# A change to a kernel

A Trainium2 kernel in raw Bass. Each change is traced through the code before it is run; then its result is given, and at the end why.

## The inputs

From the reference program:

~~~python
kernel_name = 'mk_gnn_preln_d2_gnn_r64_81c540'
~~~

The reference program's inputs, by name, type and shape:

~~~text
x: float32 [50000, 128]
src: int32 [12500]
dst: int32 [12500]
edge_attr_128: float32 [12500, 128]
L0_gnn_W_msg: float32 [256, 128]
L0_gnn_b_msg: float32 [128]
L0_gnn_W_upd: float32 [256, 128]
L0_gnn_b_upd: float32 [128]
L0_gnn_gamma: float32 [128]
L0_gnn_beta: float32 [128]
L1_gnn_Wemb: float32 [128, 128]
L1_gnn_Wq: float32 [3, 128, 128]
L1_gnn_bq: float32 [3, 128]
L1_gnn_Wk: float32 [3, 128, 128]
L1_gnn_bk: float32 [3, 128]
L1_gnn_Wv: float32 [3, 128, 128]
L1_gnn_bv: float32 [3, 128]
L1_gnn_Wo: float32 [3, 128, 128]
L1_gnn_bo: float32 [3, 128]
L1_gnn_ln1_g: float32 [3, 128]
L1_gnn_ln1_b: float32 [3, 128]
L1_gnn_W1: float32 [3, 128, 256]
L1_gnn_b1: float32 [3, 256]
L1_gnn_W2: float32 [3, 256, 128]
L1_gnn_b2: float32 [3, 128]
L1_gnn_ln2_g: float32 [3, 128]
L1_gnn_ln2_b: float32 [3, 128]
~~~

## The kernel

This version passes the check below. Parts that the changes do not touch are left out, as marked.

~~~python
from contextlib import ExitStack
import concourse.bass as bass
from concourse import mybir
F32 = mybir.dt.float32
BF16 = mybir.dt.bfloat16
F16 = mybir.dt.float16
I32 = mybir.dt.int32
ALU = mybir.AluOpType
ACT = mybir.ActivationFunctionType
P = 128
R = 4
TILE = P * R
# ... lines 13 to 18 stand in the diff
LAG = 12
PIECES = 5
# ... lines 21 to 38 left out
def build(nc, x, src, dst, edge_attr, W_msg, b_msg, W_upd, b_upd, gamma, beta, Wemb, Wq, bq, Wk, bk,
          Wv, bv, Wo, bo, ln1_g, ln1_b, W1, b1, W2, b2, ln2_g, ln2_b, out):
    N, E, L = x.shape[0], src.shape[0], Wq.shape[0]
    HD = P // HEADS
    NT = -(-N // TILE)
    NROWS = NT * TILE
    TAIL = (N - (NT - 1) * TILE) // R
    EC = -(-E // TILE)
    EROWS = EC * TILE
    T = EROWS // P
    EP = E // T
    assert NT <= 4 * EC and (EC < 10 or 4 * (EC - 1) <= NT)
    PIECE = EROWS // PIECES
    assert EC % PIECES == 0 and N % R == 0 and N < NROWS and E % T == 0 and EC % 2 == 1 and NROWS <= P * LOW
    h_tab = nc.dram_tensor("h_tab", (NROWS + EROWS, P), F32, kind="Internal").ap()
    h1_tab = nc.dram_tensor("h1_tab", (NROWS + EROWS, P), F32, kind="Internal").ap()
    h2_tab = nc.dram_tensor("h2_tab", (NROWS + EROWS, P), F32, kind="Internal").ap()
# ... lines 56 to 67 stand in the diff
            return stack.enter_context(nc.sbuf_tensor(name, shape, dt))
        def sem(name):
            return ctx.enter_context(nc.semaphore(name))
        ps = ctx.enter_context(nc.psum_tensor("ps", [P, 8, 512], F32))
        ident = sb("ident", [P, P])
        ones = sb("ones", [P, 512])
        head_sum = sb("head_sum", [P, P])
        before = sb("before", [P, P])
        earlier = sb("earlier", [P, P])
# ... lines 77 to 86 left out
        gamma_row = sb("gamma_row", [P, P])
# ... lines 88 to 93 stand in the diff
        b_mean = sb("b_mean", [P, 2])
        const_loaded = sem("const_loaded")
        pool_passed = sem("pool_passed")
# ... lines 97 to 108 left out
        table_added = sem("table_added")
# ... lines 110 to 119 stand in the diff
        dst_col_ready = sem("dst_col_ready")
        dst_line_out = sem("dst_line_out")
        dst_line_in = sem("dst_line_in")
        tables_ready = sem("tables_ready")
        wide_made = sem("wide_made")
# ... lines 125 to 132 stand in the diff
        gathered = [sem(f"gathered{i}") for i in range(4)]
        scattered = [sem(f"scattered{i}") for i in range(4)]
        u = named("u", ["stats", "std", "rstd", "shift", "normed", "turned", "turned_copy", "based", "proj", "stats2",
# ... lines 136 to 144 left out
        resolved_rows = sem("resolved_rows")
# ... lines 146 to 149 left out
        with ExitStack() as sort_ctx:
            def st(name, shape, dt=F32):
                return sb(name, shape, dt, sort_ctx)
            low_hot = st("low_hot", [P, T, LOW], BF16)
            high_hot = st("high_hot", [P, T, P], BF16)
# ... lines 155 to 161 stand in the diff
            low_c = st("low_c", [P, T])
            payload = st("payload", [P, T, 4], I32)
# ... lines 164 to 185 stand in the diff
        g2_rows = sb("g2_rows", [P, L, P])
# ... lines 187 to 189 left out
        src_idx = sb("src_idx", [P, EC, R], I32)
        dst_idx = sb("dst_idx", [P, EC, R], I32)
# ... lines 192 to 194 left out
        src_place = sb("src_place", [P, EC, R], I32)
        dst_place = sb("dst_place", [P, EC, R], I32)
        def ring(name, depth, shape, stack, dt=F32):
            return [sb(f"{name}{i}", shape, dt, stack) for i in range(depth)]
        with ExitStack() as update_ctx:
# ... lines 200 to 202 left out
            x_based = ring("x_based", 5, wide_shape, update_ctx)
            x_T = ring("x_T", 3, line, update_ctx)
            x_sum = ring("x_sum", 3, wide_shape, update_ctx)
# ... lines 206 to 238 stand in the diff
        n_T = ring("n_T", 4, [P, 512], ctx)
# ... lines 240 to 259 left out
        flat = lambda t: t[:, :, :].rearrange("p j f -> p (j f)")
        wide = lambda row: row.unsqueeze(1).to_broadcast([P, R, P])
        bank = lambda n: ps[:, n, :]
# ... lines 263 to 270 left out
        def wait_alone(eng, s, value, passed):
            eng.wait_ge(s, value)
            eng.sem_inc(passed, 1)
# ... lines 274 to 290 left out
        U_LAG = 5
        FOLD_AT = EC - 3
        u_place = {key: r for r, key in enumerate(u_order)}
        m_begun = {u_place["slot", c] - U_LAG: c for c in range(EC)}
# ... lines 295 to 300 stand in the diff
            return 16 * sum(1 for w in range(q, r, 8) if u_order[w][0] == "node")
# ... lines 302 to 315 left out
        def _(sp):
# ... lines 317 to 331 left out
            def load_x(v):
                t = u_tile(v)
                if t and t[1] == "node":
                    r, _, n = t
                    if r >= 8:
                        sp.wait_ge(u["stats"], r - 7)
                    if r >= 12:
                        sp.wait_ge(u["result"], r - 11)
                    if n == NT - 1:
                        rows = x[(NT - 1) * TILE:N, :].rearrange("(p j) f -> p (j f)", j=R)
# ... lines 342 to 373 stand in the diff
                    r, kind, n = t
                    sp.wait_ge(u["result"], r + 1)
                    sp.dma_start(rows_of(x1_tab, kind, n), flat(x_out[r % 4])).then_inc(n_stored[r % 4], 16)
# ... lines 377 to 383 left out
            sp.dma_start(map_tab.rearrange("(p j) w -> p (j w)", p=P), map_i[:, :]).then_inc(map_made, 16)
# ... lines 385 to 387 left out
                         sorted_tab.rearrange("(c p j) w -> p c (j w)", p=P, j=R)).then_inc(sorted_loaded, 16)
# ... lines 389 to 407 stand in the diff
            for l in range(L):
                weights.append((w2[:, l, :, :], W2[l].rearrange("(c k) f -> k c f", k=P)))
                weights.append((g2_rows[:, l, :], ln2_g[l].partition_broadcast(P)))
# ... lines 411 to 416 left out
            def load_rows(v):
                t = tile_of(v)
                if t and t[1] == "dense":
# ... lines 420 to 429 left out
                        sp.wait_ge(h_landed[w % 4], h_stores(w + 1, w % 4))
# ... lines 431 to 440 stand in the diff
                store_h(v - 12)
# ... lines 442 to 519 left out
        def _(pool):
            made = [0]
            def step(ins):
                made[0] += 1
                ins.then_inc(consts_step, 1)
                pool.wait_ge(consts_step, made[0])
# ... lines 526 to 539 left out
            step(pool.affine_select(out=hs, in_=hs, compare_op=ALU.is_ge, fill=0.0, base=0,
                                    pattern=[[-HD, HEADS], [0, HD]], channel_multiplier=1))
            step(pool.affine_select(out=hs, in_=hs, compare_op=ALU.is_ge, fill=0.0, base=HD - 1,
                                    pattern=[[HD, HEADS], [0, HD]], channel_multiplier=-1))
# ... lines 544 to 569 stand in the diff
            def gather_edges(v, part):
                c = m_begun.get(v)
                if c is None:
                    return
                j = part
                if part == 0:
                    if c == 0:
                        wait_alone(pool, dst_col_ready, 3, pool_passed)
                    if c >= 3:
                        wait_alone(pool, m["normed"], c - 2, pool_passed)
                        wait_alone(pool, m["turned"], c - 2, pool_passed)
                for tab, idx, rows in ((x, src_idx, m_src), (edge_attr, edge_idx, m_edge)):
                    pool.indirect_dma_start(
                        out=rows[c % 3][:, j, :], out_offset=None, in_=tab[:, :],
                        in_offset=bass.IndirectOffsetOnAxis(ap=idx[:, c, j:j + 1], axis=0)).then_inc(gathered[c % 4], 16)
# ... lines 585 to 594 left out
            def add_beta(v):
                t = u_tile(v)
                if t:
                    r, kind, n = t
                    wait_alone(pool, u["normed"], r + 1, pool_passed)
                    if r >= 5:
                        wait_alone(pool, u["summed"], r - 4, pool_passed)
# ... lines 602 to 624 stand in the diff
                t = chunk_of(v)
# ... lines 626 to 629 left out
                if part == 0:
                    if k >= 3:
                        wait_alone(pool, a["turned"], k - 2, pool_passed)
                    if k >= 5:
                        wait_alone(pool, a["update"], k - 4, pool_passed)
                    if c == 0 and l:
# ... lines 636 to 642 stand in the diff
                dst_at = dst_place[:, c, j:j + 1]
                for at, rows in ((src_at, src_ring[k % 3]), (dst_at, dst_ring[k % 5])):
                    pool.indirect_dma_start(
                        out=rows[:, j, :], out_offset=None, in_=tabs[l][:, :],
                        in_offset=bass.IndirectOffsetOnAxis(ap=at, axis=0)).then_inc(gathered[q], 16)
            def rescale(v):
                t = tile_of(v)
                if t:
                    r, kind, l, n = t
                    q = r % 4
                    wait_alone(pool, f["normed2"], r + 1, pool_passed)
                    pool.tensor_tensor(out=n_scaled[q][:, :, :], in0=n_norm2[q][:, :, :], in1=wide(g2_rows[:, l, :]),
                                       op=ALU.mult).then_inc(f["scaled"], 1)
                    wait_alone(pool, f["scaled"], r + 1, pool_passed)
                    if r >= 4:
                        wait_alone(pool, n_stored[q], stores_before(r, q), pool_passed)
                    ins = pool.tensor_tensor(out=n_out[q][:, :, :], in0=n_scaled[q][:, :, :],
# ... lines 660 to 668 stand in the diff
                q = c % 4
                wait_alone(pool, n_loaded[q], loads_before(STEPS, q) + 16 * (c // 4 + 1), pool_passed)
# ... lines 671 to 676 left out
        def _(pe):
# ... lines 678 to 681 left out
            def one(t3, t):
                return t3[:, t, :] if isinstance(t, int) else \
                    t3[:, bass.ds(t, 1), :].rearrange("p a f -> p (a f)")
# ... lines 685 to 697 left out
            pe.transpose(ps[:, 7, 0:L * NV + 1], vec_rows[0:L * NV + 1, :],
                         ident[0:L * NV + 1, 0:L * NV + 1]).then_inc(columns_made, 1)
# ... lines 700 to 719 stand in the diff
                    r, kind, n = t
                    pe.wait_ge(u["normed"], r + 1)
                    if r:
                        pe.wait_ge(u["turned_copy"], r)
                    for j in range(R):
                        tr = pe.transpose(blocks(0)[:, j, :], x_norm[r % 4][:, j, :], ident[:, :])
                    tr.then_inc(u["turned"], 1)
            def turn_message(v):
                c = m_begun.get(v)
                if c is not None:
# ... lines 730 to 735 stand in the diff
                        pe.transpose(by_row(bank(5), j), m_norm[c % 2][:, j, :], ident[:, :])
                    for j in range(R):
                        tr = pe.transpose(by_row(bank(6), j), m_edge[c % 3][:, j, :], ident[:, :])
                    tr.then_inc(m["turned"], 1)
# ... lines 740 to 758 left out
            def project_message(v):
                c = m_begun.get(v)
                if c is not None:
                    pe.wait_ge(m["turned_copy"], c + 1)
                    pe.matmul(bank(5), w_msg[:, 0, :], m_aT[c % 2][:, :], start=True, stop=False)
                    pe.matmul(bank(5), w_msg[:, 1, :], m_bT[c % 2][:, :], start=False, stop=True
                              ).then_inc(m["proj"], 1)
            def embed(v):
# ... lines 767 to 776 stand in the diff
                                       start=False, stop=j == R - 1, skip_group_check=True)
                    mm.then_inc(u["proj3"], 1)
            def turn_x1(v):
                t = u_tile(v)
                if t:
# ... lines 782 to 785 left out
# ... lines 786 to 791 stand in the diff
                    for l in range(L):
                        for n, (w, b) in enumerate(((wq[:, l, :], VO), (wk[:, l, :], VO), (wv[:, l, :], VO),
                                                    (w1[:, l, 0:P], VF2), (w1[:, l, P:2 * P], VF2))):
                            at = 2 * (5 * l + n)
# ... lines 796 to 799 left out
            for v in range(U_STEPS + U_DRAIN):
                turn_x(v - 3)
                turn_message(v - 3)
# ... lines 803 to 808 stand in the diff
# ... lines 809 to 917 left out
        def _(act):
            def copy_table(t, q):
                act.wait_ge(table_added, t + 1)
# ... lines 921 to 931 stand in the diff
                    r, kind, n = t
                    act.wait_ge(u["stats" + key], r + 1)
                    act.activation(sd[r % 4][:, :], bn[r % 4][:, :, 2], ACT.Sqrt, bias=eps[:, 0:1], scale=1.0 / P
                                   ).then_inc(u["std" + key], 1)
# ... lines 936 to 996 left out
            def keep_h(v):
                t = u_tile(v)
                if t:
                    r, kind, n = t
# ... lines 1001 to 1007 stand in the diff
                keep_x(v - 3)
                deviation_of(v - 5, "2", x_bn2, x_sd2)
# ... lines 1010 to 1104 left out
        def _(dve):
            prepared = [0]
            def prep(ins):
                prepared[0] += 1
                ins.then_inc(sort_prep, 1)
                dve.wait_ge(sort_prep, prepared[0])
            dve.wait_ge(consts_made, 2)
            dve.wait_ge(edges_loaded, 32)
            prep(dve.tensor_scalar(part_i[:, :], dst_i[:, :], LOW - 1, None, ALU.bitwise_and))
# ... lines 1114 to 1121 stand in the diff
            prep(dve.tensor_copy(payload[:, :, 1], src_i[:, :]))
            prep(dve.tensor_scalar(payload[:, :, 2], num_i[:, :], float(E - 1), None, ALU.min))
            prep(dve.tensor_copy(payload[:, :, 3], num_i[:, :]))
            def one(t3, t):
                return t3[:, t, :] if isinstance(t, int) else \
                    t3[:, bass.ds(t, 1), :].rearrange("p a f -> p (a f)")
            def col(t2, t):
                return t2[:, t:t + 1] if isinstance(t, int) else t2[:, bass.ds(t, 1)]
# ... lines 1130 to 1154 left out
            dve.wait_ge(base_step, 8)
# ... lines 1156 to 1205 stand in the diff
            dve.tensor_copy(dst_idx[:, :, :], sorted_col(0)).then_inc(dst_col_ready, 1)
            dve.tensor_copy(src_idx[:, :, :], sorted_col(1))
# ... lines 1208 to 1239 left out
            def same_of(c):
                return same[:, c * TILE:(c + 1) * TILE]
            def begin(c, t, q):
                return 0.0 if c == 0 else t[1 - q][:, 511:512]
# ... lines 1244 to 1308 left out
            def message_statistics(v):
                c = m_begun.get(v)
                if c is not None:
                    dve.wait_ge(gathered[c % 4], 128 * (c // 4 + 1))
# ... lines 1313 to 1328 stand in the diff
                    q = c % 2
                    dve.wait_ge(m["std"], c + 1)
                    dve.reciprocal(m_rs[q][:, :], m_sd[q][:, :]).then_inc(m["rstd"], 1)
                    dve.wait_ge(m["rstd"], c + 1)
# ... lines 1333 to 1338 left out
            def fold_rows(v):
# ... lines 1340 to 1346 left out
                for l in range(L):
# ... lines 1348 to 1350 left out
                    ins = dve.tensor_tensor(folded[:, l, 5:6], names[:, VB1:VB1 + 1, l], names[:, VF2:VF2 + 1, l],
# ... lines 1352 to 1362 stand in the diff
                    q = c % 2
                    dve.wait_ge(m["value"], c + 1)
                    if c:
                        dve.wait_ge(m["sums"], c)
# ... lines 1367 to 1370 left out
            def average(v):
                c = m_begun.get(v)
                if c is not None:
# ... lines 1374 to 1378 left out
                    dve.tensor_tensor(m_mean[q][:, :], m_sum[q][:, :], m_share[q][:, :], ALU.mult
                                      ).then_inc(m["mean"], 1)
            for v in range(U_STEPS + U_DRAIN):
                build_same(v)
                statistics_y(v - 5)
# ... lines 1384 to 1392 stand in the diff
                scale_y(v - 5)
# ... lines 1394 to 1565 left out
~~~

## The check

Each version is built for the chip and then run in the instruction-level simulator with its race detector on. The run must end, and the outputs must be finite and agree with the reference within bounds. A version can fail by a data race, a semaphore race, a deadlock, NaN or inf, wrong values, a read of memory that it has not written, or a refusal by the build. The simulator fills memory that was never written with NaN and refuses most reads of bytes that still belong to an earlier tile.

## Change 1, to the kernel above

~~~diff
--- before.py
+++ after.py
@@ -13,6 +13,7 @@
 LOW = 512
 EPS = 1e-5
 SKIP = 1 << 20
+FAR = 1 << 20
 FIRST = 12
 HEADS = 8
 GROUP = 3
@@ -56,12 +57,12 @@
     final_tab = nc.dram_tensor("final_tab", (EROWS, P), F32, kind="Internal").ap()
     den_tab = nc.dram_tensor("den_tab", (L * EC, HEADS, TILE), F32, kind="Internal").ap()
     inv_tab = nc.dram_tensor("inv_tab", (L * EC, HEADS, TILE), F32, kind="Internal").ap()
-    count_tab = nc.dram_tensor("count_tab", (EC, TILE), F32, kind="Internal").ap()
-    share_tab = nc.dram_tensor("share_tab", (EC, TILE), F32, kind="Internal").ap()
+    share_line = nc.dram_tensor("share_line", (EROWS,), F32, kind="Internal").ap()
+    place_line = nc.dram_tensor("place_line", (EROWS,), I32, kind="Internal").ap()
     map_tab = nc.dram_tensor("map_tab", (P * LOW, 1), I32, kind="Internal").ap()
     x1_tab = nc.dram_tensor("x1_tab", (NROWS + EROWS, P), F32, kind="Internal").ap()
     sorted_tab = nc.dram_tensor("sorted_tab", (EROWS, 4), I32, kind="Internal").ap()
-    dst_line = nc.dram_tensor("dst_line", (EROWS + R,), I32, kind="Internal").ap()
+    dst_line = nc.dram_tensor("dst_line", (EROWS + 2 * R,), I32, kind="Internal").ap()
     ctx = ExitStack()
     with ctx:
         def sb(name, shape, dt=F32, stack=ctx):
@@ -88,6 +89,7 @@
         beta_row = sb("beta_row", [P, P])
         bo0_row = sb("bo0_row", [P, P])
         ending = sb("ending", [P, R], I32)
+        num_i = sb("num_i", [P, T], I32)
         w_upc = sb("w_upc", [P, 2, P])
         means = sb("means", [P, 2, 3])
         b_stats = sb("b_stats", [P, 6])
@@ -110,10 +112,9 @@
         row_hot = sem("row_hot")
         rank_ready = sem("rank_ready")
         looked_up = sem("looked_up")
-        in_range_ready = sem("in_range_ready")
+        row_turned = sem("row_turned")
         found_ready = sem("found_ready")
         place_ready = sem("place_ready")
-        payload_copied = sem("payload_copied")
         sorted_out = [sem(f"sorted_out{i}") for i in range(4)]
         sorted_done = sem("sorted_done")
         sorted_loaded = sem("sorted_loaded")
@@ -125,8 +126,13 @@
         centered = sem("centered")
         def named(k, names):
             return {n: sem(f"{k}_{n}") for n in names}
-        m = named("m", ["stats", "std", "rstd", "normed", "turned", "turned_copy", "proj", "value", "den", "den_out",
-                        "den_in", "recip", "inv_out", "inv_in", "sums", "mean"])
+        m = named("m", ["stats", "std", "rstd", "normed", "turned", "turned_copy", "proj", "value", "inv_in", "sums",
+                        "mean"])
+        line_in = sem("line_in")
+        line_step = sem("line_step")
+        line_turned = sem("line_turned")
+        line_out = sem("line_out")
+        place_loaded = sem("place_loaded")
         a = named("a", ["turned", "turned_copy", "key_proj", "query_proj", "key", "kq", "score", "clip",
                         "exp", "value_proj", "value", "den", "den_out", "den_in", "shifted_den", "recip", "inv_out",
                         "inv_in", "sums", "attn", "rows", "update"])
@@ -155,7 +161,6 @@
             dst_rows = st("dst_rows", [P, EROWS], I32)
             dst_i = st("dst_i", [P, T], I32)
             src_i = st("src_i", [P, T], I32)
-            num_i = st("num_i", [P, T], I32)
             part_i = st("part_i", [P, T], I32)
             dst_c = st("dst_c", [P, T])
             high_c = st("high_c", [P, T])
@@ -164,22 +169,18 @@
             iota_i = st("iota_i", [P, LOW], I32)
             low_key = st("low_key", [P, LOW], F16)
             high_key = st("high_key", [P, P], F16)
-            row_lo = st("row_lo", [P, 1])
-            row_hi = st("row_hi", [P, 1])
-            row_i = st("row_i", [P, 1], I32)
             table = st("table", [P, 2, LOW])
             counts = st("counts", [P, LOW])
             running = st("running", [P, LOW])
             row_start = st("row_start", [P, 1])
-            in_range = st("in_range", [P, P])
+            ident_b = st("ident_b", [P, P], BF16)
             high_row = st("high_row", [P, 2, P])
             rank_in = st("rank_in", [P, T])
             found = st("found", [P, T])
-            place = st("place", [P, 4], I32)
+            place = st("place", [P, T], I32)
             node_ids = st("node_ids", [P, LOW], I32)
             map_at = running
             map_i = st("map_i", [P, LOW], I32)
-            load_out = st("load_out", [P, 4, 4], I32)
         wq, wk, wv, wo = (sb(f"w{n}", [P, L, P]) for n in "qkvo")
         w1 = sb("w1", [P, L, 2 * P])
         w2 = sb("w2", [P, L, 2, P])
@@ -206,33 +207,39 @@
             m_src = ring("m_src", 3, wide_shape, update_ctx)
             m_edge = ring("m_edge", 3, wide_shape, update_ctx)
             b_wide = sb("b_wide", wide_shape, F32, update_ctx)
-            x_bn, x_bn2 = (ring(f"x_bn{k}_", 4, [P, R, 3], update_ctx) for k in range(2))
+            x_bn2 = ring("x_bn2_", 4, [P, R, 3], update_ctx)
+            x_bn, x_bn3 = ([ps[:, 7, 64 * k + 16 * q:64 * k + 16 * q + 3 * R].rearrange("p (j k) -> p j k", k=3)
+                            for q in range(4)] for k in range(2))
             x_sd, x_sd2 = (ring(f"x_sd{k}_", 4, [P, R], update_ctx) for k in range(2))
             x_rs, x_rs2 = (ring(f"x_rs{k}_", 4, [P, R], update_ctx) for k in range(2))
             x_sh = ring("x_sh", 4, [P, R], update_ctx)
             m_bn = ring("m_bn", 2, [P, R, 3], update_ctx)
             m_sd = ring("m_sd", 2, [P, R], update_ctx)
             m_rs = ring("m_rs", 2, [P, R], update_ctx)
-            m_few = ring("m_few", 2, [P, R], update_ctx)
             m_norm = ring("m_norm", 2, wide_shape, update_ctx)
             m_aT = ring("m_aT", 2, line, update_ctx)
             m_bT = ring("m_bT", 2, line, update_ctx)
             m_val = sb("m_val", line, F32, update_ctx)
             m_sum = ring("m_sum", 2, line, update_ctx)
-            m_den = ring("m_den", 2, line, update_ctx)
             m_share = ring("m_share", 2, line, update_ctx)
             m_mean = ring("m_mean", 2, line, update_ctx)
             sorted_rows = sb("sorted_rows", [P, EC, R, 4], I32, update_ctx)
             dst_s = sb("dst_s", [P, EC, R], I32, update_ctx)
             dst_next = sb("dst_next", [P, EC, R], I32, update_ctx)
             same_next = sb("same_next", [P, EC, R], F32, update_ctx)
+            ln_d = sb("ln_d", [P, 3, T], I32, update_ctx)
+            ln_v = sb("ln_v", [P, 2, T], F32, update_ctx)
+            ln_s = sb("ln_s", [P, 2, T], F32, update_ctx)
+            ln_row = sb("ln_row", [1, 2, P], F32, update_ctx)
+            ln_carry = sb("ln_carry", [P, 2], F32, update_ctx)
+            ln_place = sb("ln_place", [P, T], I32, update_ctx)
+            ln_share = sb("ln_share", [P, T], F32, update_ctx)
             dst_piece = sb("dst_piece", [P, PIECE + 1], I32, update_ctx)
             x_out = ring("x_out", 4, wide_shape, update_ctx)
             x_norm3 = ring("x_norm3", 3, wide_shape, update_ctx)
             x_T3 = ring("x_T3", 3, line, update_ctx)
             h_out = ring("h_out", 4, wide_shape, update_ctx)
             bo0_wide = sb("bo0_wide", wide_shape, F32, update_ctx)
-            x_bn3 = ring("x_bn3_", 4, [P, R, 3], update_ctx)
             x_sd3, x_rs3, x_sh3 = (ring(f"x_{k}3_", 4, [P, R], update_ctx) for k in ("sd", "rs", "sh"))
         n_in = ring("n_in", 8, [P, R, P], ctx)
         n_norm = ring("n_norm", 4, [P, R, P], ctx)
@@ -295,6 +302,7 @@
         piece_at = {u_place["slot", k * EC // PIECES] - U_LAG - 2: k for k in range(PIECES)}
         weights_at = u_place["slot", 4]
         rows_at = U_STEPS + 7
+        LINE_AT = 3
         def u_tile(v):
             return (v,) + u_order[v] if 0 <= v < U_STEPS else None
         def x_loads(r, q):
@@ -342,32 +350,24 @@
                         sp.dma_start(flat(x_in[r % 12])[0:TAIL, :], rows).then_inc(n_loaded[r % 8], 16)
                     else:
                         sp.dma_start(flat(x_in[r % 12]), rows_of(x, "node", n)).then_inc(n_loaded[r % 8], 16)
-            def count_out(v):
-                c = m_begun.get(v)
-                if c is not None:
-                    sp.wait_ge(m["den"], c + 1)
-                    sp.dma_start(count_tab[c:c + 1, :], m_den[c % 2][0:1, :]).then_inc(m["den_out"], 16)
-            def count_in(v):
-                c = m_begun.get(v)
-                if c is not None:
-                    sp.wait_ge(m["den_out"], 16 * (c + 1))
-                    if c >= 2:
-                        sp.wait_ge(m["inv_out"], 16 * (c - 1))
-                    sp.dma_start(m_few[c % 2][:, :], count_tab[c].rearrange("(p t) -> p t", p=P)
-                                 ).then_inc(m["den_in"], 16)
-            def share_out(v):
-                c = m_begun.get(v)
-                if c is not None:
-                    sp.wait_ge(m["recip"], c + 1)
-                    sp.dma_start(share_tab[c].rearrange("(p t) -> p t", p=P), m_few[c % 2][:, :]
-                                 ).then_inc(m["inv_out"], 16)
             def share_in(v):
                 c = m_begun.get(v)
                 if c is not None:
-                    sp.wait_ge(m["inv_out"], 16 * (c + 1))
+                    if c == 0:
+                        sp.wait_ge(line_out, 32)
                     if c >= 2:
                         sp.wait_ge(m["mean"], c - 1)
-                    sp.dma_start(m_share[c % 2][:, :], share_tab[c].partition_broadcast(P)).then_inc(m["inv_in"], 16)
+                    sp.dma_start(m_share[c % 2][:, :], share_line[c * TILE:(c + 1) * TILE].partition_broadcast(P)
+                                 ).then_inc(m["inv_in"], 16)
+            def load_places(v):
+                if v == LINE_AT + 6:
+                    sp.wait_ge(line_step, 13)
+                    sp.dma_start(place_line.rearrange("(p t) -> p t", p=P), ln_place[:, :]).then_inc(line_out, 16)
+                    sp.dma_start(share_line.rearrange("(p t) -> p t", p=P), ln_share[:, :]).then_inc(line_out, 16)
+                elif v == LINE_AT + 8:
+                    sp.wait_ge(line_out, 32)
+                    sp.dma_start(dst_place[:, :, :], place_line.rearrange("(c p j) -> p c j", p=P, j=R)
+                                 ).then_inc(place_loaded, 16)
             def store_x1(v):
                 t = u_tile(v)
                 if t:
@@ -389,19 +389,24 @@
             for v in range(AHEAD):
                 load_x(v)
             sp.wait_ge(dst_col_ready, 2)
-            sp.dma_start(dst_line[0:EROWS].rearrange("(c p j) -> p c j", p=P, j=R),
+            sp.dma_start(dst_line[R:R + EROWS].rearrange("(c p j) -> p c j", p=P, j=R),
                          dst_s[:, :, :]).then_inc(dst_line_out, 16)
-            sp.dma_start(dst_line[EROWS:EROWS + R].unsqueeze(0), ending[0:1, :]).then_inc(dst_line_out, 16)
-            sp.wait_ge(dst_line_out, 32)
-            sp.dma_start(dst_piece[:, 1:PIECE + 1], dst_line[0:PIECE].partition_broadcast(P)).then_inc(dst_line_in, 16)
-            sp.dma_start(dst_next[:, :, :], dst_line[1:EROWS + 1].rearrange("(c p j) -> p c j", p=P, j=R)
+            sp.dma_start(dst_line[0:R].unsqueeze(0), ending[0:1, :]).then_inc(dst_line_out, 16)
+            sp.dma_start(dst_line[R + EROWS:EROWS + 2 * R].unsqueeze(0), ending[0:1, :]).then_inc(dst_line_out, 16)
+            sp.wait_ge(dst_line_out, 48)
+            for k, at in enumerate((R, R + 1, R - 1)):
+                sp.dma_start(ln_d[:, k, :], dst_line[at:at + EROWS].rearrange("(p t) -> p t", p=P)
+                             ).then_inc(line_in, 16)
+            sp.dma_start(dst_piece[:, 1:PIECE + 1], dst_line[R:R + PIECE].partition_broadcast(P)
+                         ).then_inc(dst_line_in, 16)
+            sp.dma_start(dst_next[:, :, :], dst_line[R + 1:R + EROWS + 1].rearrange("(c p j) -> p c j", p=P, j=R)
                          ).then_inc(dst_line_in, 16)
             def load_piece(v):
                 k = piece_at.get(v)
                 if k:
                     sp.wait_ge(tables_ready, 2 + k)
-                    sp.dma_start(dst_piece[:, :], dst_line[k * PIECE - 1:(k + 1) * PIECE].partition_broadcast(P)
-                                 ).then_inc(dst_line_in, 16)
+                    sp.dma_start(dst_piece[:, :], dst_line[R + k * PIECE - 1:R + (k + 1) * PIECE
+                                                              ].partition_broadcast(P)).then_inc(dst_line_in, 16)
             weights = [(wq[:, :, :], Wq.rearrange("l k f -> k l f")), (wk[:, :, :], Wk.rearrange("l k f -> k l f")),
                        (wv[:, :, :], Wv.rearrange("l k f -> k l f")), (wo[:, :, :], Wo.rearrange("l k f -> k l f")),
                        (w1[:, :, :], W1.rearrange("l k f -> k l f"))]
@@ -431,10 +436,8 @@
                     sp.dma_start(flat(n_in[r % 8]), rows_of(tabs[l], "dense", n)).then_inc(n_loaded[r % 8], 16)
             for v in range(U_STEPS + U_DRAIN):
                 load_x(v + AHEAD)
-                count_out(v - 2)
-                count_in(v - 3)
-                share_out(v - 5)
-                share_in(v - 6)
+                load_places(v)
+                share_in(v - 5)
                 load_piece(v + 12)
                 load_weight(v - weights_at)
                 store_x1(v - 7)
@@ -544,26 +547,14 @@
             step(pool.memset(eps[:, :], EPS))
             step(pool.iota(iota_i[:, :], pattern=[[1, LOW]], base=0, channel_multiplier=0))
             step(pool.iota(num_i[:, :], pattern=[[1, T]], base=0, channel_multiplier=T))
-            step(pool.iota(row_i[:, :], pattern=[[0, 1]], base=0, channel_multiplier=LOW))
             step(pool.memset(ending[:, :], -1))
             step(pool.iota(node_ids[:, :], pattern=[[1, LOW]], base=0, channel_multiplier=LOW))
             pool.sem_inc(consts_made, 1)
-            def place_out(t, q, use, first):
+            for t in range(T):
                 wait_alone(pool, place_ready, t + 1, pool_passed)
-                if not first:
-                    wait_alone(pool, sorted_out[q], 16 * use, pool_passed)
-                pool.tensor_copy(load_out[:, q, :], payload[:, t, :] if isinstance(t, int) else
-                                 payload[:, bass.ds(t, 1), :].rearrange("p a w -> p (a w)")
-                                 ).then_inc(payload_copied, 1)
-                wait_alone(pool, payload_copied, t + 1, pool_passed)
                 pool.indirect_dma_start(out=sorted_tab[:, :],
-                                        out_offset=bass.IndirectOffsetOnAxis(ap=place[:, q:q + 1], axis=0),
-                                        in_=load_out[:, q, :], in_offset=None).then_inc(sorted_out[q], 16)
-            for q in range(4):
-                place_out(q, q, 0, True)
-            with pool.Fori(1, T // 4) as i:
-                for q in range(4):
-                    place_out(4 * i + q, q, i, False)
+                                        out_offset=bass.IndirectOffsetOnAxis(ap=place[:, t:t + 1], axis=0),
+                                        in_=payload[:, t, :], in_offset=None).then_inc(sorted_out[t % 4], 16)
             for q in range(4):
                 wait_alone(pool, sorted_out[q], 16 * (T // 4), pool_passed)
             pool.sem_inc(sorted_done, 1)
@@ -602,23 +593,21 @@
                     pool.tensor_tensor(out=x_based[r % 5][:, :, :], in0=x_norm[r % 4][:, :, :],
                                        in1=wide(beta_row[:, :]), op=ALU.add).then_inc(u["based"], 1)
             def resolve(k):
-                part, n = k // (EC * R), k % (EC * R)
-                c, j = n // R, n % R
+                c, j = k // R, k % R
                 if k == 0:
                     wait_alone(pool, map_made, 16, pool_passed)
                     wait_alone(pool, dst_col_ready, 3, pool_passed)
-                place, idx = ((src_place, src_idx), (dst_place, dst_idx))[part]
                 pool.indirect_dma_start(
-                    out=place[:, c, j:j + 1], out_offset=None, in_=map_tab[:, :],
-                    in_offset=bass.IndirectOffsetOnAxis(ap=idx[:, c, j:j + 1], axis=0)).then_inc(resolved_rows, 16)
-            resolved, lookups = 0, 2 * EC * R
+                    out=src_place[:, c, j:j + 1], out_offset=None, in_=map_tab[:, :],
+                    in_offset=bass.IndirectOffsetOnAxis(ap=src_idx[:, c, j:j + 1], axis=0)).then_inc(resolved_rows, 16)
+            resolved, lookups = 0, EC * R
             for v in range(U_STEPS + U_DRAIN):
                 add_beta(v - 3)
                 for part in range(R):
-                    gather_edges(v + 4 - part, part)
+                    gather_edges(v + 6 - part, part)
                 for part in range(R):
                     gather_x(v - part, part)
-                while resolved < lookups and resolved < 2 * (v - 2):
+                while resolved < lookups and resolved < v - 2:
                     resolve(resolved)
                     resolved += 1
             def gather_rows(v, part):
@@ -636,7 +625,8 @@
                         for w in range(4):
                             wait_alone(pool, n_stored[w], stores_before(layer_end[l - 1] + 1, w), pool_passed)
                     if k == 0:
-                        wait_alone(pool, resolved_rows, 2 * 16 * EC * R, pool_passed)
+                        wait_alone(pool, resolved_rows, 16 * EC * R, pool_passed)
+                        wait_alone(pool, place_loaded, 16, pool_passed)
                         wait_alone(pool, u["stored"], 1, pool_passed)
                 j = part
                 src_at = src_place[:, c, j:j + 1]
@@ -660,9 +650,9 @@
                                              in1=wide(c_rows[:, l, :]), op=ALU.add)
                     ins.then_inc(f["joined"] if l < L - 1 else f["result"], 1)
             for v in range(-5, STEPS + DRAIN):
-                rescale(v - 7)
                 for part in range(R):
                     gather_rows(v + 4 - part, part)
+                rescale(v - 7)
             for q in range(4):
                 wait_alone(pool, n_stored[q], stores_before(STEPS, q), pool_passed)
             for c in range(EC):
@@ -700,20 +690,38 @@
             pe.wait_ge(base_step, 5)
             pe.matmul(ps[:, 1, :], ident[:, :], counts[:, :], start=True, stop=False,
                       skip_group_check=True).then_inc(table_added, 1)
+            def turn_row(t, q, first):
+                if not first:
+                    pe.wait_ge(row_hot, t - 1)
+                pe.matmul(ps[:, 5 + q, 0:P], one(high_hot, t), ident_b[:, :], start=True, stop=True
+                          ).then_inc(row_turned, 1)
             def look_up(t, q, first):
                 pe.wait_ge(table_copied, t + 1)
-                pe.wait_ge(row_hot, t + 1)
                 pe.matmul(ps[:, 1, :], one(high_hot, t), one(low_hot, t), start=False, stop=False,
                           skip_group_check=True).then_inc(table_added, 1)
+            def read_table(t, q, first):
+                pe.wait_ge(row_hot, t + 1)
                 if not first:
                     pe.wait_ge(place_ready, t - 1)
                 pe.matmul(ps[:, 2 + q, :], high_row[:, q, :], table[:, q, :], start=True,
                           stop=True).then_inc(looked_up, 1)
+            turn_row(0, 0, True)
             look_up(0, 0, True)
+            turn_row(1, 1, True)
+            read_table(0, 0, True)
             look_up(1, 1, True)
-            with pe.Fori(1, T // 2) as i:
+            turn_row(2, 0, False)
+            read_table(1, 1, True)
+            with pe.Fori(1, T // 2 - 1) as i:
                 for q in range(2):
                     look_up(2 * i + q, q, False)
+                    turn_row(2 * i + q + 1, 1 - q, False)
+                    read_table(2 * i + q, q, False)
+            look_up(T - 2, 0, False)
+            turn_row(T - 1, 1, False)
+            read_table(T - 2, 0, False)
+            look_up(T - 1, 1, False)
+            read_table(T - 1, 1, False)
             def turn_x(v):
                 t = u_tile(v)
                 if t:
@@ -730,6 +738,8 @@
                     pe.wait_ge(m["normed"], c + 1)
                     if c:
                         pe.wait_ge(m["value"], c)
+                    else:
+                        pe.wait_ge(line_step, 10)
                     if c == FOLD_AT + 1:
                         pe.wait_ge(folded_ready, 1)
                     for j in range(R):
@@ -767,10 +777,10 @@
                 t = u_tile(v)
                 if t:
                     r, kind, n = t
-                    target = (4, 7)[r % 2]
+                    target = 4
                     pe.wait_ge(u["turned_copy3"], r + 1)
-                    if r >= 2:
-                        pe.wait_ge(u["embedded"], r - 1)
+                    if r:
+                        pe.wait_ge(u["embedded"], r)
                     pe.matmul(bank(target), ident[:, :], flat(bo0_wide), start=True, stop=False, skip_group_check=True)
                     for j in range(R):
                         mm = pe.matmul(blocks(target)[:, j, :], x_T3[r % 3][:, j * P:(j + 1) * P], w_emb[:, :],
@@ -786,6 +796,16 @@
                     for j in range(R):
                         tr = pe.transpose(blocks(3)[:, j, :], x_norm3[r % 3][:, j, :], ident[:, :])
                     tr.then_inc(u["turned3"], 1)
+            def turn_lines(v):
+                if v == LINE_AT + 1:
+                    pe.wait_ge(line_step, 6)
+                    pe.transpose(ps[0:1, 6, 0:P], ln_s[:, 0, 0:1], ident[:, :])
+                    pe.transpose(ps[0:1, 6, P:2 * P], ln_s[:, 1, T - 1:T], ident[:, :]).then_inc(line_turned, 1)
+                elif v == LINE_AT + 3:
+                    pe.wait_ge(line_step, 9)
+                    for k in range(2):
+                        tr = pe.transpose(ps[:, 6, 2 * P + k:2 * P + k + 1], ln_row[0:1, k, :], ident[0:1, 0:1])
+                    tr.then_inc(line_turned, 1)
             def fold_biases(v):
                 if m_begun.get(v) == FOLD_AT:
                     pe.wait_ge(weights_loaded, 16 * (5 + 4 * L))
@@ -803,6 +823,7 @@
                 project_update(v - 4)
                 project_message(v - 4)
                 fold_biases(v - 4)
+                turn_lines(v)
                 embed(v - 10)
                 turn_x1(v - 9)
             X, Y, Z = 5, 6, 7
@@ -921,11 +942,23 @@
                 if not isinstance(t, int) or t >= 2:
                     act.wait_ge(looked_up, t - 1)
                 act.copy(table[:, q, :], ps[:, 1, :]).then_inc(table_copied, 1)
+            def copy_row(t, q):
+                act.wait_ge(row_turned, t + 1)
+                if not isinstance(t, int) or t >= 2:
+                    act.wait_ge(looked_up, t - 1)
+                act.copy(high_row[:, q, :], ps[:, 5 + q, 0:P]).then_inc(row_hot, 1)
+            copy_row(0, 0)
             copy_table(0, 0)
+            copy_row(1, 1)
             copy_table(1, 1)
-            with act.Fori(1, T // 2) as i:
+            copy_row(2, 0)
+            with act.Fori(1, T // 2 - 1) as i:
                 for q in range(2):
                     copy_table(2 * i + q, q)
+                    copy_row(2 * i + q + 1, 1 - q)
+            copy_table(T - 2, 0)
+            copy_row(T - 1, 1)
+            copy_table(T - 1, 1)
             def deviation_of(v, key, bn, sd):
                 t = u_tile(v)
                 if t:
@@ -1001,7 +1034,7 @@
                     act.wait_ge(u["proj3"], r + 1)
                     if r >= 4:
                         act.wait_ge(h_landed[r % 4], h_stores(r, r % 4))
-                    act.copy(flat(h_out[r % 4]), bank((4, 7)[r % 2])).then_inc(u["embedded"], 1)
+                    act.copy(flat(h_out[r % 4]), bank(4)).then_inc(u["embedded"], 1)
             act.wait_ge(columns_copied, 1)
             for v in range(U_STEPS + U_DRAIN):
                 keep_h(v - 11)
@@ -1114,8 +1147,7 @@
             prep(dve.tensor_copy(low_c[:, :], part_i[:, :]))
             prep(dve.tensor_copy(dst_c[:, :], dst_i[:, :]))
             prep(dve.tensor_tensor(high_c[:, :], dst_c[:, :], low_c[:, :], ALU.subtract))
-            prep(dve.tensor_copy(row_lo[:, :], row_i[:, :]))
-            prep(dve.tensor_scalar(row_hi[:, :], row_lo[:, :], float(LOW), None, ALU.add))
+            prep(dve.tensor_copy(ident_b[:, :], ident[:, :]))
             prep(dve.tensor_copy(low_key[:, :], iota_i[:, :]))
             prep(dve.tensor_scalar(high_key[:, :], iota_i[:, 0:P], float(LOW), None, ALU.mult))
             prep(dve.tensor_copy(payload[:, :, 0], dst_i[:, :]))
@@ -1156,50 +1188,39 @@
             dve.tensor_tensor(map_i[:, :], map_at[:, :], node_ids[:, :], ALU.add).then_inc(map_filled, 1)
             dve.wait_ge(map_filled, 1)
             dst_rows_t = dst_rows[:, :].rearrange("p (e t) -> p t e", t=T)
-            def rank_edges(t, q, first):
-                if not first:
-                    dve.wait_ge(row_hot, t)
-                dve.tensor_scalar(in_range[:, :], one(dst_rows_t, t), row_hi[:, 0:1], None,
-                                  ALU.is_lt).then_inc(in_range_ready, 1)
+            def rank_edges(t, first):
                 if not first:
                     dve.wait_ge(rank_ready, t)
                 dve.scalar_tensor_tensor(running[:, 0:P], one(dst_rows_t, t), col(dst_c, t), earlier[:, :],
                                          ALU.is_equal, ALU.mult, accum_out=col(rank_in, t)
                                          ).then_inc(rank_ready, 1)
-                if not isinstance(t, int) or t >= 2:
-                    dve.wait_ge(looked_up, t - 1)
-                dve.wait_ge(in_range_ready, t + 1)
-                dve.scalar_tensor_tensor(high_row[:, q, :], one(dst_rows_t, t), row_lo[:, 0:1], in_range[:, :],
-                                         ALU.is_ge, ALU.mult).then_inc(row_hot, 1)
-            def place_edges(t, q, landed):
+            def place_edges(t, q):
                 dve.wait_ge(looked_up, t + 1)
                 if not isinstance(t, int) or t:
                     dve.wait_ge(found_ready, t)
                 dve.scalar_tensor_tensor(counts[:, :], ps[:, 2 + q % 2, :], 1.0, one(low_hot, t), ALU.mult, ALU.mult,
                                          accum_out=col(found, t)).then_inc(found_ready, 1)
                 dve.wait_ge(found_ready, t + 1)
-                if not isinstance(t, int) or t >= 4:
-                    dve.wait_ge(sorted_out[q], 16 * landed)
-                dve.tensor_tensor(place[:, q:q + 1], col(found, t), col(rank_in, t),
+                dve.tensor_tensor(col(place, t), col(found, t), col(rank_in, t),
                                   ALU.add).then_inc(place_ready, 1)
             dve.wait_ge(columns_made, 1)
             dve.tensor_copy(vec_cols[:, :], ps[:, 7, 0:L * NV + 1]).then_inc(columns_copied, 1)
             dve.wait_ge(base_step, 5)
             dve.wait_ge(dst_rows_loaded, 16)
-            rank_edges(0, 0, True)
-            rank_edges(1, 1, False)
-            place_edges(0, 0, 0)
-            def rank_and_place(t, q, landed):
-                rank_edges(t + 1, (q + 1) % 2, False)
-                place_edges(t, q, landed)
+            rank_edges(0, True)
+            rank_edges(1, False)
+            place_edges(0, 0)
+            def rank_and_place(t, q):
+                rank_edges(t + 1, False)
+                place_edges(t, q)
             for t in range(1, 4):
-                rank_and_place(t, t, 0)
+                rank_and_place(t, t)
             with dve.Fori(1, T // 4 - 1) as i:
                 for q in range(4):
-                    rank_and_place(4 * i + q, q, i)
+                    rank_and_place(4 * i + q, q)
             for q in range(3):
-                rank_and_place(T - 4 + q, q, T // 4 - 1)
-            place_edges(T - 1, 3, T // 4 - 1)
+                rank_and_place(T - 4 + q, q)
+            place_edges(T - 1, 3)
             dve.wait_ge(sorted_loaded, 16)
             sorted_col = lambda k: sorted_rows[:, :, :, k]
             dve.tensor_copy(dst_s[:, :, :], sorted_col(0)).then_inc(dst_col_ready, 1)
@@ -1313,16 +1334,41 @@
                     if c >= 2:
                         dve.wait_ge(m["normed"], c - 1)
                     pair_stats(dve, m_bn[c % 2], m_src[c % 3]).then_inc(m["stats"], 1)
-            def count_edges(v):
-                c = m_begun.get(v)
-                if c is not None:
-                    q = c % 2
-                    if c >= 2:
-                        dve.wait_ge(m["den_out"], 16 * (c - 1))
-                    if c:
-                        dve.wait_ge(m["den"], c)
-                    dve.tensor_tensor_scan(m_den[q][:, :], same_of(c), ones[:, :], begin(c, m_den, q), ALU.mult,
-                                           ALU.add).then_inc(m["den"], 1)
+            def line_tables(v):
+                made = [0]
+                def step(ins):
+                    made[0] += 1
+                    ins.then_inc(line_step, 1)
+                    dve.wait_ge(line_step, made[0])
+                if v == LINE_AT:
+                    dve.wait_ge(line_in, 48)
+                    step(dve.tensor_tensor(ln_v[:, 0, :], ln_d[:, 0, :], ln_d[:, 1, :], ALU.is_equal))
+                    step(dve.tensor_tensor(ln_v[:, 1, :], ln_d[:, 0, :], ln_d[:, 2, :], ALU.is_equal))
+                    step(dve.scalar_tensor_tensor(ln_v[:, 0, :], ln_v[:, 0, :], float(FAR), num_i[:, :], ALU.mult,
+                                                  ALU.add))
+                    step(dve.scalar_tensor_tensor(ln_v[:, 1, :], ln_v[:, 1, :], -float(FAR), num_i[:, :], ALU.mult,
+                                                  ALU.add))
+                    step(dve.tensor_tensor_scan(ln_s[:, 0, ::-1], ones[:, 0:T], ln_v[:, 0, ::-1], 2.0 * FAR, ALU.mult,
+                                                ALU.min))
+                    step(dve.tensor_tensor_scan(ln_s[:, 1, :], ones[:, 0:T], ln_v[:, 1, :], -2.0 * FAR, ALU.mult,
+                                                ALU.max))
+                elif v == LINE_AT + 2:
+                    made[0] = 6
+                    dve.memset(ln_row[0:1, 0, P - 1:P], 2.0 * FAR)
+                    step(dve.memset(ln_row[0:1, 1, 0:1], -2.0 * FAR))
+                    dve.wait_ge(line_turned, 1)
+                    step(dve.tensor_tensor_scan(ln_row[0:1, 0, P - 2::-1], ones[0:1, 0:P - 1],
+                                                ps[0:1, 6, P - 1:0:-1], 2.0 * FAR, ALU.mult, ALU.min))
+                    step(dve.tensor_tensor_scan(ln_row[0:1, 1, 1:P], ones[0:1, 0:P - 1], ps[0:1, 6, P:2 * P - 1],
+                                                -2.0 * FAR, ALU.mult, ALU.max))
+                elif v == LINE_AT + 4:
+                    made[0] = 9
+                    dve.wait_ge(line_turned, 2)
+                    step(dve.tensor_copy(ln_carry[:, :], ps[:, 6, 2 * P:2 * P + 2]))
+                    dve.tensor_scalar(ln_place[:, :], ln_s[:, 0, :], ln_carry[:, 0:1], float(NROWS), ALU.min, ALU.add)
+                    step(dve.tensor_scalar(ln_v[:, 0, :], ln_s[:, 1, :], ln_carry[:, 1:2], -1.0, ALU.max, ALU.mult))
+                    step(dve.scalar_tensor_tensor(ln_v[:, 1, :], ln_v[:, 0, :], 1.0, num_i[:, :], ALU.add, ALU.add))
+                    step(dve.reciprocal(ln_share[:, :], ln_v[:, 1, :]))
             def normalise_message(v):
                 c = m_begun.get(v)
                 if c is not None:
@@ -1352,11 +1398,6 @@
                                             ALU.add)
                 ins.then_inc(folded_ready, 1)
                 dve.wait_ge(folded_ready, 1)
-            def invert_counts(v):
-                c = m_begun.get(v)
-                if c is not None:
-                    dve.wait_ge(m["den_in"], 16 * (c + 1))
-                    dve.reciprocal(m_few[c % 2][:, :], m_few[c % 2][:, :]).then_inc(m["recip"], 1)
             def sum_messages(v):
                 c = m_begun.get(v)
                 if c is not None:
@@ -1384,9 +1425,8 @@
                 join(v - 6)
                 scales_of(v - 1, "", x_bn, x_sd, x_rs, x_sh, "normed")
                 message_statistics(v)
-                count_edges(v - 1)
+                line_tables(v)
                 normalise_message(v - 2)
-                invert_counts(v - 4)
                 sum_messages(v - 5)
                 fold_rows(v - 5)
                 average(v - 8)
~~~

### Trace

1. Hunks in order.
 - `FAR` added; DRAM `count_tab`, `share_tab` replaced by `share_line`, `place_line`; `dst_line` gains R entries at the front.
 - `num_i` moves from the sort stack to `ctx`.
 - Semaphores: `in_range_ready`, `payload_copied` and five of `m` go; `row_turned`, `line_*`, `place_loaded` come.
 - `x_bn`, `x_bn3` become views of PSUM bank 7; `m_few`, `m_den` go; `ln_*` tiles come.
 - SP: `count_out`, `count_in`, `share_out` go; `load_places` comes; `share_in` moves to `v - 5`; `dst_line` offsets shift by R.
 - Pool: unrolled scatter straight from `payload`; edge gathers at `v + 6`; dst lookups dropped; `rescale` after `gather_rows`.
 - PE/ACT: `turn_row`, `copy_row` on banks 5 and 6; `turn_lines` on bank 6; `embed` on bank 4 only.
 - DVE: shorter `rank_edges`; `line_tables`; `count_edges`, `invert_counts` go.

2. Sort pipeline, first trips. PE: turn 0, look 0, turn 1, read 0, look 1, turn 2, read 1. ACT: row 0, table 0, row 1, table 1, row 2. Does it lock? Look 0 needs `table_copied` 1, and ACT needs only `row_turned` 1 and the first `table_added`. Read 0 needs `row_hot` 1. Look 1 needs `table_copied` 2, which needs `table_added` 2 from look 0. Row 2 waits `looked_up` 1 from read 0. Turn 2 waits `row_hot` 1, so bank 5 has been emptied. It moves.

3. Middle trip i=5: look 10, turn 11 (`row_hot` 10, bank 6), read 10 (`row_hot` 11, `place_ready` 9), look 11, turn 12 on bank 5, read 11. ACT copies table 10, row 11, table 11, row 12, each slot guarded by `looked_up` t-1. The last trip, i = T/2-2, turns T-3 and T-2; the tail turns T-1. T = 4·EC, so no index is skipped. All counts close.

4. Is the transposed row the old row? `one(high_hot, t)` transposed against `ident_b` gives [high, edge], both operands BF16, with 0/1 entries exact. The old row held the range test on the same edges e·T+t. `ident_b` is written in `prep`; PE waits `base_step` 5, which follows on DVE. The build lines of `high_hot` are left out; nothing printed contradicts.

5. `place` and scatter. Each column is written once, so the removed wait on `sorted_out` protected a slot that no longer exists. `payload` is complete before any `place_ready`. Each of four semaphores receives T/4 DMAs of 16, matching `16 * (T // 4)`. `rank_in` column t is ordered: `rank_edges(t + 1)` waits `rank_ready` t+1, and the final one is followed by a `found_ready` T wait on a later DVE instruction.

6. Sort memory reuse: `ln_d` may lie over sort tiles. Its DMA follows `dst_line_out` 48, after `dst_col_ready` 2, after `sorted_loaded`. The scatters' reads end before `sorted_done`, and PE, ACT and DVE sort reads feed those places. Closed. The sum shrinks in `update_ctx`: `m_den` freed 4096 bytes, while `ln_row` takes 1024 and the others 4·9·T+8.

7. `line_tables` values. `ln_d` slots hold self, next and previous; the ends read `ending` = -1. Slot 0 is position where the next differs, plus FAR otherwise; a backward min gives the run's last position in a partition. Slot 1, forward max, gives the first. The row scans give exclusive carries: outputs P-2..0 take inputs P-1..1, outputs 1..P-1 take 0..P-2, and P-1 and 0 get memset ends. `ln_place` = last + NROWS; `ln_share` = 1/(pos - first + 1), the running count the removed scan produced. Integers stay below 2^24, so fp32 is exact. Negative slice steps are not shown elsewhere; the Trainium skill does not say how the builder takes them, though an access pattern step of -1 is named among VectorE's modes.

8. `line_step` counts: six at v=3; 7, 8, 9 at v=5; 10 to 13 at v=7. PE waits 6 and 9, `turn_message` waits 10, SP waits 13. The unincremented memset and `ln_place` precede counted instructions on VectorE, whose queue the Trainium skill page on PSUM calls strict FIFO; each is followed by a waited step. `ln_place` is therefore behind 13. The PSUM scan has one PSUM input and `ones` in SBUF, which is legal.

9. Deadlock around bank 6? PE v=4 needs DVE v=3; DVE v=5 needs PE v=4; PE v=6 needs DVE v=5; DVE v=7 needs PE v=6. The first `turn_message` must come after PE v=6. Its step is `u_place["slot", 0] - 5 + 3`; the construction of `u_order` is left out, with `FIRST = 12` printed. If slot 0 is at 12, message 0 turns at v=10, gathers start at `v + 6` with v=1, and SP's `share_in` comes at v=12 after `load_places` at 9 and 11. That fits; a slot before 11 would lose gathers, but nothing printed shows one.

10. Early gathers: c>=3 waits `normed` and `turned` c-2. Pool step m_c-6 must not precede what PE step m_(c-3)+3 needs. `add_beta(v - 3)` runs first in each step, and about eight steps across three slots suffice; with NT near 4·EC the slots lie several steps apart. The lookup rate halves with the lookup count, so `EC * R` still completes.

11. `rescale` after `gather_rows`: the first chunk of a layer waits for all stores of the previous layer. The last rescale is at end+7, and now must lie in an earlier step than the gather at g-4. With g = end+15 the gather is at end+11, which leaves four steps. The tile map is left out; the margin is present.

12. `dst_place` now comes from `place_line`; Pool waits `place_loaded` 16 before the first gather of `gather_rows`, and SP waits `line_out` 32 before reading. `resolved_rows` falls to `16 * EC * R`, matching EC·R lookups.

13. Bank 7. DVE writes `x_bn` and `x_bn3`; ACT reads `bn[r % 4][:, :, 2]`. Per-slot bytes keep the same `stats`/`std` guards at depth 4, and the two views lie at columns 0-59 and 64-123, disjoint. `embed` left bank 7 (`target = 4`), and the earlier column transpose is consumed by the same DVE. Yet ACT reading tile r and DVE writing tile r+1 of `x_bn3` share a bank and quadrants with no order between them. The Trainium skill page on PSUM states that such a pair collides on the chip even on disjoint columns. Whether the simulator's detector treats ScalarE against VectorE at bank grain is not settled by the printed code. This stays open as the main risk.

14. `embed` on one bank: PE step r+10 waits `embedded` r, and ACT performs `keep_h(r-1)` at its step r+10, needing `proj3` of r-1 and an earlier tile's `h_landed`. No cycle.

15. Weighing: every byte-level order, count and value traced closes. The riskiest access is `x_bn` in bank 7, closed by bytes through `act.wait_ge(u["stats" + key], r + 1)` but not by bank. Slot placement and `LAG` come next. The forecast is that the change passes, with a PSUM bank conflict as the likeliest failure.

Verdict before the run: it passes the check (chance of passing: 62 in 100).

### Result

The version failed with a data race.

~~~text
PsumBankConflict: PSUM bank conflict (core 0): DVE WRITE(ps) and the earlier Activation READ(ps) both use PSUM bank 7, partitions 0-31, and nothing orders them: the earlier instruction is Activation instruction #228 and engine DVE is only synchronized with Activation instructions through #221.
Prior Instruction I-26835 : ACT Activation wait:S[u_stats]>=6 out=[dt.float32@x_sd0_1_set:[[4, 128], [1, 4]]] in=[dt.float32@ps_set+3602:[[4096, 128], [3, 4]], dt.float32@eps_set:[[1, 128], [1, 1]], 0.0078125, 0] func=ActivationFunctionType.Sqrt  update:S[u_std]++1
Current Instruction I-38007 : DVE BNStats wait:S[u_result]>=1 out=[dt.float32@ps_set+3648:[[4096, 128], [1, 6]]] in=[dt.float32@x_out0_set:[[512, 128], [1, 128], [128, 2]]] 
~~~

## Trying a fix

Step 13 found it: offset 3602 is `x_bn[1]`, read by ScalarE for `u_stats` 6; offset 3648 is `x_bn3[0]`, written by VectorE. Both lie in bank 7 without order. SBUF rings cure every such pair; `ln_place` and `ln_share` can reuse dead slices to pay for them.

~~~diff
--- before.py
+++ after.py
@@ -208,7 +208,5 @@
             m_edge = ring("m_edge", 3, wide_shape, update_ctx)
             b_wide = sb("b_wide", wide_shape, F32, update_ctx)
-            x_bn2 = ring("x_bn2_", 4, [P, R, 3], update_ctx)
-            x_bn, x_bn3 = ([ps[:, 7, 64 * k + 16 * q:64 * k + 16 * q + 3 * R].rearrange("p (j k) -> p j k", k=3)
-                            for q in range(4)] for k in range(2))
+            x_bn, x_bn2 = (ring(f"x_bn{k}_", 4, [P, R, 3], update_ctx) for k in range(2))
             x_sd, x_sd2 = (ring(f"x_sd{k}_", 4, [P, R], update_ctx) for k in range(2))
             x_rs, x_rs2 = (ring(f"x_rs{k}_", 4, [P, R], update_ctx) for k in range(2))
@@ -233,6 +231,5 @@
             ln_row = sb("ln_row", [1, 2, P], F32, update_ctx)
             ln_carry = sb("ln_carry", [P, 2], F32, update_ctx)
-            ln_place = sb("ln_place", [P, T], I32, update_ctx)
-            ln_share = sb("ln_share", [P, T], F32, update_ctx)
+            ln_place, ln_share = ln_d[:, 0, :], ln_s[:, 1, :]
             dst_piece = sb("dst_piece", [P, PIECE + 1], I32, update_ctx)
             x_out = ring("x_out", 4, wide_shape, update_ctx)
@@ -241,4 +238,5 @@
             h_out = ring("h_out", 4, wide_shape, update_ctx)
             bo0_wide = sb("bo0_wide", wide_shape, F32, update_ctx)
+            x_bn3 = ring("x_bn3_", 4, [P, R, 3], update_ctx)
             x_sd3, x_rs3, x_sh3 = (ring(f"x_{k}3_", 4, [P, R], update_ctx) for k in ("sd", "rs", "sh"))
         n_in = ring("n_in", 8, [P, R, P], ctx)
~~~

The statistics leave PSUM and keep their ring guards, so bank 7 has no such pair. The rings take 384 bytes a partition; the two reused slices return 8·T. `ln_d` slot 0 is last read before `line_step` 2 and `ln_s` slot 1 before 11, so both overwrites are ordered. The SBUF total and shifted addresses bring some risk; the margins of steps 10 and 11 could hide a second fault. A pass is more likely than not. Chance of passing: 77 in 100.

The patched version passed the check.

The patch cures the fault: the statistics share no PSUM bank, and the check passes; the patched version was not run on a chip. It gives up keeping `x_bn` and `x_bn3` out of SBUF. That the slice reuse is needed is not proven. `target = 4` with its wait on `u["embedded"]` for r stays, although bank 7 no longer holds statistics.

## Why change 1 failed

The PSUM page that step 13 cites gives the deciding rule: order two engines by bank × quadrant, not by address. Before the change both rings were SBUF tensors, which have no such rule, and the `stats` and `std` waits sufficed slot by slot.

A chip is exposed too: that page measured a ScalarE read with a VectorE write in one bank × quadrant raising `PSUM_COLLISION`, colliding reads mostly returning wrong data. The accesses must overlap in time; no run of this kernel on a chip is shown.

The trace in hindsight. Step 13 saw the hazard, cited the right rule and then left it open: "Whether the simulator's detector treats ScalarE against VectorE at bank grain is not settled by the printed code." Yet the check as printed covers data races, and the rule makes the pair a hazard whatever the columns. The step's own pair, tile r against r+1 of `x_bn3`, was within reach; the reported pair crosses `x_bn` and `x_bn3`. Step 15 then forecast a pass over a hazard no line closed. The printed `64 * k + 16 * q` puts all eight slots in bank 7, and the per-key `stats` and `std` waits order neither chain against the other.

Step 6 also claimed "The sum shrinks" without bounding T. The new line tiles cost 36·T + 1032 bytes against about 4512 freed (`m_den`, `m_few`, two rings), so it shrinks only for T up to 96; here T is 100, so by these counts it grows. Step 8's order for `ln_place` was borne out: three counted instructions follow it on the same queue, each waited on, before SP's wait for 13 can pass. The patched version keeps those instructions, with `ln_place` and `ln_share` now slices of `ln_d` and `ln_s`.

To carry over. When small per-tile buffers move from SBUF into one PSUM bank, list every engine that touches any slot and demand an order between each cross-engine pair of accesses that share a 32-partition quadrant of the bank, because slot-by-slot waits that sufficed in SBUF do not order accesses to different slots of it.
